# A change to a kernel

A Trainium2 kernel in raw Bass. Each change is traced through the code before it is run; then its result is given, and at the end why.

## The inputs

From the reference program:

~~~python
kernel_name = 'mk_gps_d2_gnn_r32_a1d1ba'
~~~

The reference program's inputs, by name, type and shape:

~~~text
x: float32 [3125, 256]
src: int32 [50000]
dst: int32 [50000]
edge_attr_3: float32 [50000, 3]
L0_gnn_W: float32 [256, 256]
L0_gnn_a_src: float32 [8, 32]
L0_gnn_a_dst: float32 [8, 32]
L0_gnn_edge_W: float32 [256, 3]
L0_gnn_edge_b: float32 [256]
L0_gnn_bias: float32 [256]
L0_mix_wq: float32 [256, 256]
L0_mix_wk: float32 [256, 256]
L0_mix_wv: float32 [256, 256]
L0_mix_wo: float32 [256, 256]
L0_mix_bo: float32 [256]
L0_mix_ln_k_g: float32 [64]
L0_mix_ln_k_b: float32 [64]
L0_mix_ln_v_g: float32 [64]
L0_mix_ln_v_b: float32 [64]
L0_ffn_gate_w: float32 [256, 8]
L0_ffn_gate_b: float32 [8]
L0_ffn_w1: float32 [8, 256, 1024]
L0_ffn_b1: float32 [8, 1024]
L0_ffn_w2: float32 [8, 1024, 256]
L0_ffn_b2: float32 [8, 256]
L1_gnn_W1: float32 [256, 512]
L1_gnn_att_src1: float32 [4, 128]
L1_gnn_att_dst1: float32 [4, 128]
L1_gnn_b1: float32 [512]
L1_gnn_W2: float32 [512, 256]
L1_gnn_att_src2: float32 [1, 256]
L1_gnn_att_dst2: float32 [1, 256]
L1_gnn_b2: float32 [256]
L1_mix_W_qkv: float32 [256, 384]
L1_mix_W_out: float32 [128, 256]
L1_mix_b_out: float32 [256]
L1_ffn_router_w: float32 [32, 256]
L1_ffn_router_b: float32 [32]
L1_ffn_W1: float32 [32, 256, 64]
L1_ffn_b1: float32 [32, 64]
L1_ffn_W2: float32 [32, 64, 256]
L1_ffn_b2: float32 [32, 256]
~~~

## The kernel

This version passes the check below. Parts that the changes do not touch are left out, as marked.

~~~python
from contextlib import ExitStack
import concourse.bass as bass
from concourse import mybir
F32 = mybir.dt.float32
BF16 = mybir.dt.bfloat16
I32 = mybir.dt.int32
FP8 = mybir.dt.float8e4
ALU = mybir.AluOpType
ACT = mybir.ActivationFunctionType
AX = mybir.AxisListType.X
P = 128
N = 3125
D = 256
E = 50000
NT = -(-N // P)
NLAST = N - (NT - 1) * P
NPAD = NT * P
U = 5
EB = 256
NB = -(-E // EB)
W = NB + NT - 1
SUB = EB // P
WS = W * SUB
WC = 2
WP = W // WC
# ... lines 26 to 28 left out
H0, DH0 = 8, 32
MH, MD = 4, 64
# ... lines 31 to 39 left out
ROW0 = H0 * (DH0 + 1)
# ... lines 41 to 48 left out
    def sbuf(self, name, shape, dt=F32):
        return self.stack.enter_context(self.nc.sbuf_tensor(name, shape, dt))
# ... lines 51 to 58 left out
    def sem(self, name):
        s = self.nc.alloc_semaphore(f"{self.name}_{name}")
        self.sems.append(s)
        return s
    def sem_sw(self, name):
        return self.nc.alloc_semaphore(f"{self.name}_{name}")
    def sbuf(self, name, shape, dt=F32):
        return self.stack.enter_context(self.nc.sbuf_tensor(f"{self.name}_{name}", shape, dt))
# ... lines 67 to 81 left out
def split3(step, out, value, rest):
    dve = step.engine
    step(dve.tensor_copy(out[0], value))
    step(dve.tensor_tensor(rest[0], value, out[0], ALU.subtract))
    step(dve.tensor_copy(out[1], rest[0]))
    step(dve.tensor_tensor(rest[1], rest[0], out[1], ALU.subtract))
    step(dve.tensor_copy(out[2], rest[1]))
def aligned(engine, first, last):
    return engine.bass.Fori(first, last, engines=[engine.engine], head_slot={engine.engine: 0})
class Steps:
    def __init__(self, engine, sem):
        self.engine, self.sem, self.n = engine, sem, 0
# ... lines 94 to 97 left out
def edge_items(prog, K, x, dst):
    with Stage(prog, "items") as st:
# ... lines 100 to 123 left out
        attr_parts = K.arena_b[0:WP, 3072:3072 + WC * 10 * EB // 2].bitcast(BF16).rearrange("p (c k e) -> p c k e", c=WC, k=10)
# ... lines 125 to 152 left out
        s_rows = st.sem("rows")
# ... lines 154 to 157 left out
        s_turn = st.sem("turn")
# ... lines 159 to 166 left out
        def _(sp):
# ... lines 168 to 184 left out
            planes = K.edge_rows.rearrange("g (m a e) -> (g m) a e", m=2, a=2)
# ... lines 186 to 200 left out
        def _(pool):
# ... lines 202 to 214 left out
            for c in range(WC):
                at = [bass.IndirectOffsetOnAxis(ap=b_col[:, c, a:a + 1], axis=0) for a in range(3)]
                pool.indirect_dma_start(gdst[:, c, :], None, K.dst_s, at[0]).then_inc(s_gather, 16)
                pool.indirect_dma_start(gsrc[:, c, :], None, K.src_s, at[0]).then_inc(s_gather, 16)
                for a in range(3):
                    pool.indirect_dma_start(gattr[:, c, a, :], None, K.attr_s, at[a]).then_inc(s_gather, 16)
            pool.wait_ge(s_gather, 16 * 5 * WC)
        @block.vector
        def _(dve):
# ... lines 224 to 237 left out
            dve.sem_inc(s_count, 1)
# ... lines 239 to 298 left out
def layer_norm(prog, K, name):
    with Stage(prog, name) as st:
# ... lines 301 to 307 left out
        s_xn, s_turn, s_free = st.sem("xn"), st.sem("turn"), st.sem("free")
# ... lines 309 to 337 left out
        def _(act):
            act.wait_ge(s_mom, 7)
            act.activation(std[:, :], var[:, :], ACT.Sqrt, bias=K.eps[:, 0:1]).then_inc(s_std, 1)
            with act.Fori(0, NT // U) as i:
                for j in range(U):
                    t = i * U + j
                    act.wait_ge(s_turn, t + 1)
                    act.activation(K.xn_t[:, :, bass.ds(t * P, P)], ps[:, j, 0:2, :], ACT.Copy).then_inc(s_free, 1)
# ... lines 346 to 353 left out
def order_edges(prog, K, A):
    SLOTS = NB * EB
    L = SLOTS // P
    dst = A["dst"].rearrange("b e -> (b e)")
    with Stage(prog, "order") as st:
        here = K.xn[:, 0:2, :].rearrange("p t d -> p (t d)")[:, 0:L].bitcast(I32)
        after = K.xn[:, 2:4, :].rearrange("p t d -> p (t d)")[:, 0:L].bitcast(I32)
# ... lines 361 to 367 left out
        attr = st.sbuf("attr", [P, 3])
        bits = st.sbuf("bits", [P, 1], I32)
        digit = st.sbuf("digit", [P, 1])
        hot = st.sbuf("hot", [P, P])
# ... lines 372 to 378 left out
        planes = K.arena_a[:, 5 * L:10 * L].rearrange("p (a j) -> p a j", a=5)
# ... lines 380 to 383 left out
        s_read, s_sent, s_load, s_store = (st.sem_sw(n) for n in ("read", "sent", "load", "store"))
        s_hot, s_mm, s_used, s_rank, s_step, s_split = (st.sem(n) for n in ("hot", "mm", "used", "rank", "step", "split"))
        block = st.block()
        @block.sync
        def _(sp):
# ... lines 389 to 394 left out
            sp.dma_start(K.attr_s, A["attr"]).then_inc(s_copy, 16)
            sp.wait_ge(s_copy, 48)
        @block.gpsimd
        def _(pool):
# ... lines 399 to 405 left out
            with pool.If(unsorted > 0):
                pool.wait_ge(s_copy, 48)
                for turn, (pi, ai, po, ao) in enumerate(((A["pair"], A["attr_rows"], K.pair_a, K.attr_a),
                                                         (K.pair_a, K.attr_a, K.pair_b, K.attr_b))):
                    with pool.Fori(0, L) as b:
                        pool.wait_ge(s_used, 2 * L * turn + b + 1)
                        pool.nop(nofuse=True)
                        pool.dma_start(pair[:, :], pi[bass.ds(b * P, P), :]).then_inc(s_read, 16)
                    with pool.Fori(0, L) as b:
                        pool.wait_ge(s_used, 2 * L * turn + L + b + 1)
                        pool.nop(nofuse=True)
                        pool.dma_start(pair[:, :], pi[bass.ds(b * P, P), :]).then_inc(s_read, 16)
                        pool.dma_start(attr[:, :], ai[bass.ds(b * P, P), :]).then_inc(s_load, 16)
                        pool.wait_ge(s_rank, L * turn + b + 1)
                        pool.wait_ge(s_load, 16 * (L * turn + b + 1))
                        pool.nop(nofuse=True)
                        at = bass.IndirectOffsetOnAxis(ap=rank[:, 0:1], axis=0)
                        pool.indirect_dma_start(po, at, pair[:, :], None).then_inc(s_sent, 16)
                        pool.indirect_dma_start(ao, at, attr[:, :], None).then_inc(s_sent, 16)
                        pool.wait_ge(s_sent, 32 * (L * turn + b + 1))
                        pool.nop(nofuse=True).then_inc(s_step, 1)
                pool.dma_start(pairs, K.pair_b.rearrange("(p j) a -> p j a", p=P)).then_inc(s_load, 16)
                pool.dma_start(attrs, K.attr_b.rearrange("(p j) a -> p j a", p=P)).then_inc(s_load, 16)
                pool.wait_ge(s_split, 5)
                for a, out in enumerate((K.src_s, K.dst_s)):
                    pool.dma_start(out.rearrange("b e -> (b e)").rearrange("(p j) -> p j", p=P), planes[:, a, :].bitcast(I32)).then_inc(s_store, 16)
                for a in range(3):
                    pool.dma_start(K.attr_s[a * NB:(a + 1) * NB, :].rearrange("b e -> (b e)").rearrange("(p j) -> p j", p=P),
                                   planes[:, 2 + a, :]).then_inc(s_store, 16)
# ... lines 435 to 437 left out
        def _(pe):
# ... lines 439 to 443 left out
            with pe.If(unsorted > 0):
                with pe.Fori(0, 4 * L) as b:
                    pe.wait_ge(s_hot, b + 1)
                    pe.matmul(ps_b[:, :], lhsT=tri[:, :], rhs=hot[:, :], start=True, stop=True)
                    pe.matmul(ps_n[:, :], lhsT=ones[:, :], rhs=hot[:, :], start=True, stop=True).then_inc(s_mm, 1)
            pe.nop(nofuse=True)
        @block.vector
        def _(dve):
# ... lines 452 to 459 left out
            with dve.If(unsorted > 0):
                def one_hot(turn, b, n):
# ... lines 462 to 469 left out
                    dve.tensor_scalar(hot[:, :], digit_id[:, :], digit[:, 0:1], None, ALU.is_equal).then_inc(s_hot, 1)
                    dve.wait_ge(s_mm, n + 1)
                dve.sem_inc(s_used, 1)
                for turn in range(2):
                    dve.memset(count[:, :], 0.0)
                    dve.drain()
                    with dve.Fori(0, L) as b:
# ... lines 477 to 480 left out
                        dve.nop(nofuse=True).then_inc(s_used, 1)
# ... lines 482 to 485 left out
                    with dve.Fori(0, L) as b:
# ... lines 487 to 490 left out
                        dve.tensor_tensor(spread[:, :], spread[:, :], hot[:, :], ALU.mult)
# ... lines 492 to 497 left out
                        dve.nop(nofuse=True).then_inc(s_used, 1)
                dve.wait_ge(s_load, 16 * (2 * L + 2))
                for a in range(2):
                    dve.tensor_copy(planes[:, a, :].bitcast(I32), pairs[:, :, a]).then_inc(s_split, 1)
                for a in range(3):
                    dve.tensor_copy(planes[:, 2 + a, :], attrs[:, :, a]).then_inc(s_split, 1)
                dve.wait_ge(s_split, 5)
            dve.nop(nofuse=True)
def load_rows(sp, sem, dst, rows):
    return sp.dma_start(dst, rows.partition_broadcast(P).rearrange("p a d -> p (a d)")).then_inc(sem, 16)
def project_l0(prog, K, A):
    R = DH0 + 1
    with Stage(prog, "proj0") as st:
# ... lines 511 to 520 left out
        groups = U * 2 * MH
        gsum = st.sbuf("gsum", [P, groups])
        gmean = st.sbuf("gmean", [P, groups])
        gsq = st.sbuf("gsq", [P, groups])
        gstd = st.sbuf("gstd", [P, groups])
        grstd = st.sbuf("grstd", [P, groups])
# ... lines 527 to 540 left out
        def _(sp):
# ... lines 542 to 553 left out
            with sp.Fori(0, NT) as t:
                sp.wait_ge(s_hout, t + 1)
                sp.dma_start(K.table0[bass.ds(t * P, P), 0:ROW0], K.tab0[:, t, :]).then_inc(s_table, 16)
            sp.wait_ge(s_adout, NT)
            sp.dma_start(K.table0[:, ROW0:ROW0 + H0].rearrange("(t p) h -> p t h", p=P), K.att_n[:, :, 0:H0]).then_inc(s_table, 16)
            sp.wait_ge(s_table, 16 * (NT + 1))
        @block.gpsimd
        def _(pool):
            st.clear_stale(pool)
            pool.memset(K.tab0[:, :, :].rearrange("p t (h r) -> p (t h) r", r=R)[:, :, DH0:R], 1.0).then_inc(s_ones, 1)
# ... lines 564 to 609 left out
        def _(act):
            def tile_out(t):
                act.wait_ge(s_h, t + 1)
                act.activation(K.tab0[:, t, :].rearrange("p (h r) -> p h r", r=R)[:, :, 0:DH0],
                               ps_h[:, t % 2, 0:D].rearrange("p (h d) -> p h d", d=DH0), ACT.Copy).then_inc(s_hout, 1)
                act.activation(K.att_n[:, t, :], ps_h[:, t % 2, D:D + 2 * H0], ACT.Copy).then_inc(s_adout, 1)
                act.wait_ge(s_kv, t + 1)
                act.activation(kv[:, t, :], ps_kv[:, t % 2, :], ACT.Copy).then_inc(s_kvout, 1)
# ... lines 618 to 627 left out
        def _(dve):
# ... lines 629 to 634 left out
            for a, tmp in ((0, att_w), (1, att_w2)):
                step(dve.tensor_tensor(tmp[:, :, :], w[:, :, 0:D], att[:, a, :].unsqueeze(1).broadcast_to([P, 2, D]), ALU.mult))
                dve.tensor_reduce(w[:, :, D + a * H0:D + (a + 1) * H0], tmp[:, :, :].rearrange("p k (h d) -> p k h d", h=H0),
                                  AX, ALU.add).then_inc(s_wa, 1)
            for c in range(NT // U):
                part = kv[:, c * U:(c + 1) * U, :].rearrange("p t (g d) -> p (t g) d", d=MD)
                dve.wait_ge(s_kvout, (c + 1) * U)
                step(dve.tensor_reduce(gsum[:, :], part, AX, ALU.add))
                step(dve.tensor_scalar(gmean[:, :], gsum[:, :], 1.0 / MD, None, ALU.mult))
                dve.tensor_tensor(part, part, gmean[:, :].unsqueeze(2).broadcast_to([P, groups, MD]), ALU.subtract).then_inc(s_cen, 1)
                dve.wait_ge(s_sq, c + 1)
                dve.tensor_reduce(gsq[:, :], square[:, :, :].rearrange("p t (g d) -> p (t g) d", d=MD), AX, ALU.add).then_inc(s_var, 1)
                dve.wait_ge(s_std, c + 1)
                step(dve.reciprocal(grstd[:, :], gstd[:, :]))
                dve.tensor_tensor(part, part, grstd[:, :].unsqueeze(2).broadcast_to([P, groups, MD]), ALU.mult).then_inc(s_norm, 1)
            step(dve.memset(kv_t[:, :, :], 0.0))
            dve.wait_ge(s_c, 1)
            for h in range(2):
                ins = dve.tensor_scalar(kv_t[h * MD:(h + 1) * MD, :, h * MD:(h + 1) * MD],
                                        ps_c[h * MD:(h + 1) * MD, :, h * MD:(h + 1) * MD], 1.0 / N, None, ALU.mult)
            ins.then_inc(s_bd, 1)
            dve.wait_ge(s_kvo, 1)
            dve.tensor_copy(kvo[:, :, :], ps_m[:, :, 0:D]).then_inc(s_kvos, 1)
            dve.wait_ge(s_m, 1)
            dve.tensor_copy(K.mix[:, :, :], ps_c[:, :, 0:D]).then_inc(s_kvos, 1)
            dve.wait_ge(s_kvos, 2)
# ... lines 661 to 675 stand in the diff
        enc_w = st.sbuf("enc_w", [R, D])
        enc_rest = st.sbuf("enc_rest", [R, 2, D])
# ... lines 678 to 755 stand in the diff
                        for s in range(SUB):
                            for c in range(3):
                                ins = pe.matmul(ps_hd[:, m, s, 0:D + H], lhsT=hot[:, q, edges[s]],
                                                rhs=near[:, window, c, :], start=(c == 0), stop=(c == 2))
# ... lines 760 to 801 stand in the diff
                g = i * Q + q
                dve.wait_ge(s_load[q], 32 * (i + 1))
                dve.wait_ge(s_hd, G * g + G)
                dve.tensor_scalar(hot[:, q, :], rel[:, q, :], K.iota_part[:, 0:1], None, ALU.is_equal).then_inc(s_hot, 1)
# ... lines 806 to 820 stand in the diff
                    if q + 2 < Q:
                        one_hot(i, q + 2)
                    elif not tail:
# ... lines 824 to 831 stand in the diff
            for c in range(2):
                for u in range(NT // U):
# ... lines 834 to 840 stand in the diff
            step(dve.tensor_scalar(part_is[:, 2:3], K.iota_part[0:R, :], float(2 * R // 3), None, ALU.is_ge))
            step(dve.tensor_tensor(part_is[:, 1:2], part_is[:, 0:1], part_is[:, 2:3], ALU.add))
            step(dve.tensor_scalar(part_is[:, 1:2], part_is[:, 1:2], -1.0, 1.0, ALU.mult, ALU.add))
            step(dve.tensor_scalar(enc_rows[:, :], enc_parts[:, 0, :], part_is[:, 0:1], None, ALU.mult))
# ... lines 845 to 856 stand in the diff
            turned = flat[:, 0:WS * H].rearrange("p (j c h) -> p j c h", c=C, h=H)
            view = al.rearrange("p (c j) h -> p j c h", c=C)
            for c in range(C):
# ... lines 860 to 867 stand in the diff
        q = n % Q
        if n >= Q:
            pool.wait_ge(s_free[q], 16 * (n // Q))
        for s in range(SUB):
            pool.indirect_dma_start(rows[:, q, s, :], None, table,
                                    bass.IndirectOffsetOnAxis(ap=K.src_col[:, w * SUB + s:w * SUB + s + 1], axis=0)).then_inc(K.gath[q], 16)
def store_rows(queue, K, kept, first, rows, count, s_free):
    Q = rows.shape[1]
    for n in range(count):
        q = n % Q
        queue.wait_ge(K.gath[q], K.gathered[q] + 16 * SUB * (n // Q + 1))
        queue.dma_start(kept[(first + n) * EB:(first + n + 1) * EB, :].rearrange("(s p) r -> p s r", p=P),
                        rows[:, q, :, :]).then_inc(s_free[q], 16)
    for q in range(Q):
        queue.wait_ge(s_free[q], 16 * len(range(q, count, Q)))
def count_gathered(K, n, Q):
    for q in range(Q):
        K.gathered[q] += 16 * SUB * len(range(q, n, Q))
def edge_scores_l1(prog, K, name, H, C, RW, table, kept):
    with Stage(prog, name) as st:
        G, Q, QL = 2, 5, 10
        GS = G * SUB
        T3 = NT + 3
        al = K.al[:, 0:WS * H].rearrange("p (s h) -> p s h", h=H)
        flat = K.xn[:, :, :].rearrange("p t d -> p (t d)")
        hot_bits = st.sbuf("hot", [P, QL, G * EB], BF16)
        hot = hot_bits[:, :, :].bitcast(FP8).rearrange("p q (m a e) -> p q m a e", m=G, a=2)
        spare = K.arena_a[:, K.arena_a.shape[1] - WS * T3 // 2:] if H == 1 else K.arena_b[:, 0:WS * T3 // 2]
        pick = spare.bitcast(BF16).rearrange("p (k n) -> p k n", n=T3)
        at = WS * H1
        prod = flat[:, at:at + Q * GS * H * T3].rearrange("p (q k n) -> p q k n", q=Q, k=GS)
        at += Q * GS * H1 * T3
        near = flat[:, at:at + W * H * 3 // 2].bitcast(BF16).rearrange("p (w h c) -> p w h c", h=H, c=3)
        src_terms = st.sbuf("src_terms", [P, 3, H, NT], BF16)
        dst_t = st.sbuf("dst_t", [NT, H, P])
        is_window = st.sbuf("is_window", [NT, W])
        rest = st.sbuf("rest", [P, 2, H, NT])
        near_rest = K.arena_a[:, 0:2 * H * W].rearrange("p (r h w) -> p r h w", r=2, h=H)
        held = K.arena_a[:, 2 * H * W:2 * H * W + KQ * SUB * RW].rearrange("p (q s r) -> p q s r", q=KQ, s=SUB)
# ... lines 907 to 909 left out
        s_load = [st.sem(f"load{q}") for q in range(QL)]
        s_pick = [st.sem(f"pick{c}") for c in range(2)]
        s_free = [st.sem(f"free{q}") for q in range(KQ)]
        s_terms, s_turn, s_near, s_mm, s_prod, s_red, s_fin = (
            st.sem(n) for n in ("terms", "turn", "near", "mm", "prod", "red", "fin"))
        turns = W // (G * QL)
# ... lines 916 to 918 left out
        def _(sp):
            with aligned(sp, 0, turns) as i:
                for q in range(QL):
                    g = i * QL + q
                    sp.wait_ge(s_mm, g + 1)
                    sp.dma_start(hot_bits[:, q, :], K.hots[bass.ds(g * P, P), :]).then_inc(s_load[q], 16)
        @block.scalar
        def _(act):
            first = QL * GS
            act.dma_start(pick[:, 0:first, :].rearrange("p k n -> p (k n)"), K.picks[:, 0:first * T3]).then_inc(s_pick[0], 16)
            act.dma_start(pick[:, first:, :].rearrange("p k n -> p (k n)"), K.picks[:, first * T3:]).then_inc(s_pick[1], 16)
            store_rows(act, K, kept, 0, held, early, s_free)
# ... lines 931 to 935 left out
        def _(pe):
            pe.sem_inc(s_mm, QL)
            for h in range(H):
                ins = pe.transpose(ps_t[0:NT, h * P:(h + 1) * P], K.att_n[:, :, H + h], K.ident[:, :])
            ins.then_inc(s_turn, 1)
            pe.wait_ge(s_terms, 2)
            for h in range(H):
                ins = pe.matmul(ps_n[:, h // 2, (h % 2) * W:(h % 2 + 1) * W], lhsT=dst_t[:, h, :], rhs=is_window[:, :], start=True, stop=True)
            ins.then_inc(s_near, 1)
            pe.wait_ge(s_terms, 12)
            for g in range(W // G):
                    q = g % QL
                    pe.wait_ge(s_load[q], 16 * (g // QL + 1))
                    pe.wait_ge(s_prod, g + 1)
                    for m in range(G):
                        for s in range(SUB):
                            k = m * SUB + s
                            at_k = ps[:, q % Q, k * H * T3:(k + 1) * H * T3].rearrange("p (h t) -> p h t", t=T3)
                            for c in range(3):
                                pe.matmul(at_k[:, :, 0:NT], lhsT=hot[:, q, m, 1, s * P:(s + 1) * P],
                                          rhs=src_terms[:, c, :, :], start=(c == 0), stop=(c == 2))
                            ins = pe.matmul(at_k[:, :, NT:T3], lhsT=hot[:, q, m, 0, s * P:(s + 1) * P],
                                            rhs=near[:, g * G + m, :, :], start=True, stop=True)
                    ins.then_inc(s_mm, 1)
        @block.vector
        def _(dve):
            def mask(i, q):
                g = i * QL + q
                dve.wait_ge(s_mm, g + 1 + QL)
                dve.wait_ge(s_red, g + 1)
                dve.tensor_tensor(prod[:, q % Q, :, :].rearrange("p k (h t) -> p k h t", t=T3), ps[:, q % Q, 0:GS * H * T3].rearrange("p (k h t) -> p k h t", k=GS, t=T3),
                                  pick[:, bass.ds(g * GS, GS), :].unsqueeze(2).broadcast_to([P, GS, H, T3]), ALU.mult).then_inc(s_prod, 1)
            def total(i, q):
                g = i * QL + q
                dve.wait_ge(s_prod, g + 1 + Q)
                dve.tensor_reduce(al[:, bass.ds(g * GS, GS), :].rearrange("p k h -> p (k h)") if H == 1 else al[:, bass.ds(g * GS, GS), :],
                                  prod[:, q % Q, :, :].rearrange("p k (h t) -> p (k h) t", t=T3) if H == 1 else prod[:, q % Q, :, :].rearrange("p k (h t) -> p k h t", t=T3),
                                  AX, ALU.add).then_inc(s_red, 1)
            def turn(i, head=False):
                for q in range(QL):
                    mask(i, q)
                    if q:
                        total(i, q - 1)
                    elif not head:
                        total(i - 1, QL - 1)
            step = Steps(dve, s_terms)
# ... lines 982 to 984 left out
            split3(step, [src_terms[:, c, :, :] for c in range(3)], K.att_n[:, :, 0:H].rearrange("p t h -> p h t"), [rest[:, r, :, :] for r in range(2)])
            dve.wait_ge(s_near, 1)
            if H == 1:
                split3(step, [near[:, :, 0, c] for c in range(3)], ps_n[:, 0, 0:W], [near_rest[:, r, 0, :] for r in range(2)])
            else:
                split3(step, [near[:, :, :, c].rearrange("p w (b a) -> p b a w", a=2) for c in range(3)],
                       ps_n[:, :, 0:2 * W].rearrange("p b (a w) -> p b a w", a=2),
                       [near_rest[:, r, :, :].rearrange("p (b a) w -> p b a w", a=2) for r in range(2)])
            for s in (s_prod, s_red):
                dve.sem_inc(s, Q)
# ... lines 995 to 997 left out
            with aligned(dve, 0, turns - 1) as i:
                turn(i + 1)
            total(turns - 1, QL - 1)
            dve.wait_ge(s_red, W // G + Q)
            turned = flat[:, 0:WS * H].rearrange("p (j c h) -> p j c h", c=C, h=H)
            view = al.rearrange("p (c j) h -> p j c h", c=C)
            for c in range(C):
                ins = dve.scalar_tensor_tensor(turned[:, :, c, :], view[:, :, c, :], NEG_SLOPE, view[:, :, c, :], ALU.mult, ALU.max)
            ins.then_inc(s_fin, 1)
            dve.wait_ge(s_fin, 1)
        count_gathered(K, early, KQ)
def segment_softmax(prog, K, name, H, C, keep_max=None, RW=0, table=None, kept=None):
    J = WS // C
    R, L = C * H, J * P
    G = min(4, 512 // P)
    with Stage(prog, name) as st:
        al = K.al[:, 0:WS * H].rearrange("p (s h) -> p s h", h=H)
        turn = K.xn[:, :, :].rearrange("p t d -> p (t d)")[:, 0:WS * H]
# ... lines 1016 to 1018 left out
        run = st.sbuf("run", [R, L]) if H == 1 else K.arena_b[0:R, 0:L]
# ... lines 1020 to 1028 left out
        turns = J // G
# ... lines 1030 to 1035 left out
        def _(sp):
            for pen, rows in ((pen_p, K.pen_prev), (pen_n, K.pen_next)):
                sp.dma_start(pen,
                             bass.AP(tensor=rows.tensor, offset=0, ap=[[L, C], [0, H], [1, L]])).then_inc(s_pen, 16)
            if late:
                store_rows(sp, K, kept, early, held, late, s_free)
# ... lines 1042 to 1082 left out
        def _(act):
            for g in range(turns):
                act.wait_ge(s_turn, g + 1)
                act.activation(score[:, g * G * P:(g + 1) * G * P], ps_in[0:R, g % 2, 0:G * P], ACT.Copy).then_inc(s_score, 1)
            act.wait_ge(s_diff, 1)
            act.activation(score[:, :], score[:, :], ACT.Exp).then_inc(s_exp, 1)
            def put(out, b):
                act.activation(out, ps_in[:, b % 2, 0:G * R].rearrange("p (j c h) -> p c j h", j=G, h=H), ACT.Copy).then_inc(s_out, 1)
# ... lines 1091 to 1093 left out
            if keep_max is not None:
                kept = keep_max.rearrange("p (c j) h -> p c j h", j=J)
# ... lines 1096 to 1098 left out
                act.activation(keep_max[:, :, H], K.last_col[:, :], ACT.Copy).then_inc(s_out, 1)
# ... lines 1100 to 1135 left out
def aggregate(prog, K, name, H, RW, table, kept, acc, extra):
# ... lines 1137 to 1139 left out
    with Stage(prog, name) as st:
        U2, QH, J = 4, 5, J1
# ... lines 1142 to 1144 left out
        al = K.al[:, 0:WS * H].rearrange("p (s h) -> p s h", h=H)
        xn = K.xn[:, :, :].rearrange("p t d -> p (t d)")
# ... lines 1147 to 1150 left out
        hot = st.sbuf("hot", [P, QH, SUB, P])
        ps = st.psum("ps", [P, U2, B, 512])
        s_gath, gathered = K.gath, list(K.gathered)
# ... lines 1154 to 1156 left out
        rows, landed = {}, {}
# ... lines 1158 to 1166 left out
        def _(sp):
            for n, w in enumerate(STAGED):
                if n >= QS:
                    sp.wait_ge(s_sum, STAGED[n - QS] + 1)
                sp.dma_start(rows[w][:, :, 0:RW], kept[n * EB:(n + 1) * EB, :].rearrange("(s p) r -> p s r", p=P)).then_inc(s_rows[n % QS], 16)
        @block.gpsimd
        def _(pool):
# ... lines 1174 to 1177 left out
            for n, w in enumerate(direct):
                if n >= QD:
                    pool.wait_ge(s_sum, direct[n - QD] + 1)
                for s in range(SUB):
                    pool.indirect_dma_start(rows[w][:, s, 0:RW], None, table,
                                            bass.IndirectOffsetOnAxis(ap=K.src_col[:, w * SUB + s:w * SUB + s + 1], axis=0)).then_inc(s_gath[n % QD], 16)
        @block.scalar
        def _(act):
            for w in range(W):
                act.wait_ge(*landed[w][0:2])
                act.activation(rows[w][:, :, RW:RW + X], extra[:, w * SUB:(w + 1) * SUB, :], ACT.Copy).then_inc(s_act, 1)
# ... lines 1189 to 1194 left out
        def _(pe):
            if B * part > RW + X:
                pe.wait_ge(s_pad, QD + QS)
            for w in range(W):
# ... lines 1199 to 1201 left out
                if w >= U2:
                    pe.wait_ge(s_acc, w - U2 + 2)
# ... lines 1204 to 1209 left out
        def _(dve):
            def message(i, j):
                w = i * J + j
                dve.tensor_tensor(hot[:, j % QH, :, :], K.iota_row[:, :].unsqueeze(1).broadcast_to([P, SUB, P]),
                                  K.rel_col[:, bass.ds(w * SUB, SUB)].unsqueeze(2).broadcast_to([P, SUB, P]), ALU.is_equal).then_inc(s_ready, 1)
# ... lines 1215 to 1219 left out
            def add(i, j):
# ... lines 1221 to 1225 left out
                dve.tensor_tensor(out, out, ps[:, j % U2, :, 0:part], ALU.add).then_inc(s_acc, 1)
# ... lines 1227 to 1238 left out
            dve.wait_ge(s_acc, W + 1)
        for q in range(QD):
            K.gathered[q] += 16 * SUB * (len(direct) // QD)
def aggregate_l0(prog, K):
    H, acc, blank = H0, K.acc0, K.slots1
    R = DH0 + 1
    with Stage(prog, "sum0") as st:
        Q, U2 = 5, 4
        J = Q * U2
        AHEAD = 2
        al = K.al[:, 0:WS * H].rearrange("p (s h) -> p s h", h=H)
        rows = st.sbuf("rows", [P, Q, SUB, ROW0])
        hot = st.sbuf("hot", [P, Q, SUB, P])
        away = st.sbuf("away", [P, 2, SUB, P])
        one = st.sbuf("one", [P, 1])
# ... lines 1254 to 1258 left out
        s_one, s_away, s_hot, s_msg0, s_msg1, s_sum, s_acc = (st.sem(n) for n in ("one", "away", "hot", "msg0", "msg1", "sum", "acc"))
        turns = W // J
        block = st.block()
        @block.sync
        def _(sp):
            with aligned(sp, 0, turns) as i:
                for j in range(J):
                    w, q = i * J + j, j % Q
                    sp.wait_ge(s_sum, w + 1)
                    sp.dma_start(rows[:, q, :, :], K.edge_h0[bass.ds(w * EB, EB), :].rearrange("(s p) r -> p s r", p=P)).then_inc(s_rows[q], 16)
        @block.scalar
        def _(act):
# ... lines 1271 to 1273 left out
            def distance(i, j):
                w = i * J + j
                act.wait_ge(s_hot, w + 1)
# ... lines 1277 to 1279 left out
            def one_hot(i, j):
# ... lines 1281 to 1283 left out
                act.activation(hot[:, q, :, :], away[:, j % 2, :, :], ACT.Relu, bias=one[:, 0:1], scale=-1.0).then_inc(s_hot, 1)
            act.sem_inc(s_hot, 2)
            act.wait_ge(s_one, 1)
# ... lines 1287 to 1308 left out
        def _(pe):
            pe.sem_inc(s_sum, Q)
# ... lines 1311 to 1351 left out
    R = DH0 + 1
# ... lines 1353 to 1410 left out
def route_l0(prog, K, A):
    FAR = 1.0e6
    with Stage(prog, "route0") as st:
# ... lines 1414 to 1419 left out
        logits, tmp, hot, before, placed = (st.sbuf(n, [P, NT, E0]) for n in ("logits", "tmp", "hot", "before", "placed"))
        total, upto = st.sbuf("total", [P, NT, E0]), st.sbuf("upto", [P, NT, E0])
        best, pick, esum, prob, place, kept, slot, far, away = (
# ... lines 1423 to 1425 left out
        s_w, s_const, s_logits, s_dve, s_hot, s_count = (st.sem(n) for n in ("w", "const", "logits", "dve", "hot", "count"))
# ... lines 1427 to 1452 left out
        def _(pe):
# ... lines 1454 to 1460 left out
            flat = hot[:, :, :].rearrange("p t e -> p (t e)")
# ... lines 1462 to 1503 left out
def experts_l0(prog, K, A):
# ... lines 1505 to 1507 left out
    with Stage(prog, "moe0") as st:
# ... lines 1509 to 1511 left out
        rows = [a[:, at + e * M * D:at + (e + 1) * M * D].rearrange("p (m d) -> p m d", m=M) for e in range(2)]
# ... lines 1513 to 1520 left out
        T3, QR, LAG = NT + 3, 8, 3
# ... lines 1522 to 1525 left out
        hot = hot_bits.bitcast(FP8)
        groups = W // 2
# ... lines 1528 to 1530 left out
        s_pick, s_picks, s_hot = st.sem("pick"), st.sem_sw("picks"), st.sem("hot")
# ... lines 1532 to 1537 left out
        def _(sp):
            sp.dma_start(b1[:, :], A["f0_b1"]).then_inc(s_b, 16)
            load_rows(sp, s_b, b2[:, :, :].rearrange("p e d -> p (e d)"), A["f0_b2"])
            def load(e, j):
                sp.dma_start(rows[j][:, 0:M - 1, :], K.slots[bass.ds(e * CAP, (M - 1) * P), :].rearrange("(m p) d -> p m d", p=P)).then_inc(s_in[j], 16)
                sp.dma_start(rows[j][0:size[-1], M - 1, :], K.slots[bass.ds(e * CAP + (M - 1) * P, size[-1]), :]).then_inc(s_in[j], 16)
# ... lines 1544 to 1665 left out
def project_l1(prog, K, A):
    R = DH1 + 1
    with Stage(prog, "proj1") as st:
# ... lines 1669 to 1675 left out
        s_w, s_wa, s_dve, s_one, s_h, s_a, s_row, s_att = (st.sem(n) for n in ("w", "wa", "dve", "one", "h", "a", "row", "att"))
# ... lines 1677 to 1729 left out
def linear_attention_l1(prog, K, A):
    KD = LH * LD
    with Stage(prog, "mix1") as st:
# ... lines 1733 to 1739 left out
        G = -(-N // 512)
# ... lines 1741 to 1855 left out
def middle_l1(prog, K, A):
    R = DH1 + 1
    HW = H1 * DH1
    with Stage(prog, "mid1") as st:
# ... lines 1860 to 1876 left out
        s_one, s_weights = st.sem("one"), st.sem("weights")
# ... lines 1878 to 2034 left out
def route_l1(prog, K, A):
    with Stage(prog, "route1") as st:
        shape = [P, NT, E1]
        WIDE = NT * E1
# ... lines 2039 to 2044 left out
        logits, tmp, hot, total = (K.al[:, k * WIDE:(k + 1) * WIDE].rearrange("p (t e) -> p t e", e=E1) for k in range(4))
        upto, before, placed = (K.arena_b[:, k * WIDE:(k + 1) * WIDE].rearrange("p (t e) -> p t e", e=E1) for k in range(3))
# ... lines 2047 to 2050 left out
        which = st.sbuf("which", [P, T1])
        ps_l = st.psum("ps_l", [P, 2, 512])
        ps_c = st.psum("ps_c", [P, 2, 2, 512])
        s_w, s_const, s_logits, s_dve, s_hot, s_count, s_slot = (st.sem(n) for n in ("w", "const", "logits", "dve", "hot", "count", "slot"))
# ... lines 2055 to 2075 left out
        def _(pe):
# ... lines 2077 to 2083 left out
            flat = hot.rearrange("p t e -> p (t e)")
# ... lines 2085 to 2123 left out
def experts_l1(prog, K, A):
    with Stage(prog, "moe1") as st:
        Q, U2 = 4, 2
# ... lines 2127 to 2131 left out
        rows, w, xs_t, h_t, y = tile.values()
# ... lines 2133 to 2137 left out
        s_b, s_one, s_t, s_xt, s_h, s_ht, s_y, s_yb = (st.sem(n) for n in ("b", "one", "t", "xt", "h", "ht", "y", "yb"))
        turns = T1 // Q
# ... lines 2140 to 2170 left out
            def turn(i, head=False, tail=False):
                for q in range(Q):
                    if q + 1 < Q:
                        turn_rows(i, q + 1)
                    elif not tail:
                        turn_rows(i + 1, 0)
                    up(i, q)
                    if q:
                        down(i, q - 1)
                    elif not head:
                        down(i - 1, Q - 1)
# ... lines 2182 to 2191 left out
        def _(act):
            def load(i, q):
                j = i * Q + q
                act.wait_ge(s_y, j + 1)
                act.dma_start(rows[:, q, :], K.slots1[bass.ds(j * P, P), :]).then_inc(s_in[q], 16)
# ... lines 2197 to 2200 left out
            def turn(i, tail=False):
                for q in range(Q):
                    j = i * Q + q
                    if q + 2 < Q:
                        load(i, q + 2)
                    elif not tail:
                        load(i + 1, q + 2 - Q)
                    expert = act.value_load(K.expert_at[0:1, bass.ds(j, 1)], min_val=0, max_val=E1 - 1)
                    act.wait_ge(s_h, j + 1 + Q)
                    act.wait_ge(s_y, j + 1)
                    act.activation(h_t[0:F1, q, :], ps_h[0:F1, q % U2, 0:P], ACT.Relu, bias=b1[:, bass.ds(expert, 1)]).then_inc(s_ht, 1)
# ... lines 2212 to 2227 left out
            def turn(i, tail=False):
                for q in range(Q):
                    if q + 1 < Q:
                        turned(i, q + 1)
                    elif not tail:
                        turned(i + 1, 0)
                    if isinstance(i, int) and i * Q + q == 0:
                        continue
                    back = (i, q - 1) if q else (i - 1, Q - 1)
                    result(*back, stored=not (isinstance(i, int) and back[0] == 0))
# ... lines 2238 to 2283 left out
def stages(prog, K, A, out):
# ... lines 2285 to 2299 left out
    for H, C, RW, table, kept, acc in ((H1, C1, H1 * (DH1 + 1), K.table1, K.kept1, K.acc1),
                                       (1, C2, D + 1, K.table2, K.kept2, K.acc2)):
        keep = K.al[:, WS * H:WS * (2 * H + 1)].rearrange("p (s h) -> p s h", h=H + 1)
# ... lines 2303 to 2314 left out
def build(nc, A, out):
    with ExitStack() as stack:
        prog = Program(nc, stack)
        K = Keep()
        K.x = prog.sbuf("x", [P, NT, D])
        K.xn = prog.sbuf("xn", [P, NT, D])
        K.xn_t = prog.sbuf("xn_t", [P, 2, NPAD])
        K.ident = prog.sbuf("ident", [P, P])
        K.iota_row = prog.sbuf("iota_row", [P, P])
        K.iota_part = prog.sbuf("iota_part", [P, 1])
        K.eps = prog.sbuf("eps", [P, 1])
        K.src_col = prog.sbuf("src_col", [P, WS], I32)
        K.rel_col = prog.sbuf("rel_col", [P, WS])
        K.last_col = prog.sbuf("last_col", [P, WS])
        K.hi_col = prog.sbuf("hi_col", [P, WS], BF16)
        K.window = prog.sbuf("window", [P, W], I32)
        K.src_s = prog.dram("src_s", [NB, EB], I32)
        K.dst_s = prog.dram("dst_s", [NB, EB], I32)
        K.attr_s = prog.dram("attr_s", [3 * NB, EB])
        K.pair_a, K.pair_b = (prog.dram(f"pair_{n}", [NB * EB, 2], I32) for n in "ab")
        K.attr_a, K.attr_b = (prog.dram(f"attr_{n}", [NB * EB, 3]) for n in "ab")
        K.slots1 = prog.dram("slots1", [T1 * P, D])
        K.y_slots1 = prog.dram("y_slots1", [T1 * P, D])
        K.expert_at = prog.sbuf("expert_at", [P, T1], I32)
        K.slots = prog.dram("slots", [E0 * CAP, D])
        K.key_flat = prog.dram("key_flat", [WS * P + 2])
        K.attr_parts = prog.dram("attr_parts", [ENC_ROWS // 3, W * EB], BF16)
        K.edge_rows = prog.dram("edge_rows", [W // 2, 2 * 2 * EB], BF16)
        K.pen_prev = prog.dram("pen_prev", [WS * P])
        K.pen_next = prog.dram("pen_next", [WS * P])
        K.table0 = prog.dram("table0", [NPAD, ROW0 + H0])
        K.edge_h0 = prog.dram("edge_h0", [W * EB, ROW0])
        K.arena_a = prog.sbuf("arena_a", [P, NT * 526])
        K.arena_b = prog.sbuf("arena_b", [P, NT * H0 * (DH0 + 1)])
        K.tab0 = K.arena_b[:, :].rearrange("p (t r) -> p t r", t=NT)
        K.acc0 = K.arena_a[:, 0:NT * H0 * (DH0 + 1)].rearrange("p (t r) -> p t r", t=NT)
        K.al = prog.sbuf("al", [P, WS * (2 * H1 + 1)])
        K.slot_to = prog.sbuf("slot_to", [P, NT], I32)
        K.slot_from = prog.sbuf("slot_from", [P, NT], I32)
        K.gate = prog.sbuf("gate", [P, NT])
        K.y_slots = prog.dram("y_slots", [E0 * CAP, D])
        K.table1 = prog.dram("table1", [NPAD, H1 * (DH1 + 1)])
        K.table2 = prog.dram("table2", [NPAD, D + 1])
        K.hots = prog.dram("hots", [W // 2 * P, 2 * EB], BF16)
        K.picks = prog.dram("picks", [P, WS * (NT + 3)], BF16)
        K.kept1 = prog.dram("kept1", [len(STAGED) * EB, H1 * (DH1 + 1)])
        K.kept2 = prog.dram("kept2", [len(STAGED) * EB, D + 1])
        width = H1 * (DH1 + 1) + H1 + 1
        K.acc1 = K.arena_a[:, 0:NT * (width + width % 2)].rearrange("p (t c) -> p t c", t=NT)
        K.acc2 = K.arena_a[:, 0:NT * (D + 3)].rearrange("p (t c) -> p t c", t=NT)
        K.tab2 = K.arena_b[:, 0:NT * (D + 1)].rearrange("p (t c) -> p t c", t=NT)
        K.att_n = prog.sbuf("att_n", [P, NT, 2 * H0])
        K.mix = prog.sbuf("mix", [P, 2, D])
        K.gath = [nc.alloc_semaphore(f"gath{q}") for q in range(8)]
        K.gathered = [0] * 8
# ... lines 2370 to 2417 left out
~~~

## The check

Each version is built for the chip and then run in the instruction-level simulator with its race detector on. The run must end, and the outputs must be finite and agree with the reference within bounds. A version can fail by a data race, a semaphore race, a deadlock, NaN or inf, wrong values, a read of memory that it has not written, or a refusal by the build. The simulator fills memory that was never written with NaN and refuses most reads of bytes that still belong to an earlier tile.

## Change 1, to the kernel above

~~~diff
--- before.py
+++ after.py
@@ -661,15 +661,16 @@
 def edge_scores_l0(prog, K, A):
     H, C = H0, C0
     with Stage(prog, "score0") as st:
-        G, Q, U2 = 2, 5, 2
+        G, Q, U2, QR = 2, 5, 2, 6
         GS = G * SUB
         R = ENC_ROWS
         al = K.al[:, 0:WS * H].rearrange("p (s h) -> p s h", h=H)
         near = K.arena_a[:, 0:NT * 3 * (D + H) // 2].bitcast(BF16).rearrange("p (t c d) -> p t c d", t=NT, c=3)
+        near_h = [near[:, :, c, :].rearrange("p t (h r) -> p t h r", h=H) for c in range(3)]
         flat = K.xn[:, :, :].rearrange("p t d -> p (t d)")
         al2 = flat[:, 0:WS * H].rearrange("p (s h) -> p s h", h=H)
-        enc = flat[:, WS * H:WS * H + U2 * SUB * D].rearrange("p (u n) -> p u n", u=U2)
-        prod = flat[:, WS * H + U2 * SUB * D:WS * H + 2 * U2 * SUB * D].rearrange("p (u n) -> p u n", u=U2)
+        enc = flat[:, WS * H:WS * H + U2 * SUB * ROW0].rearrange("p (u n) -> p u n", u=U2)
+        prod = flat[:, WS * H + U2 * SUB * ROW0:WS * H + 2 * U2 * SUB * ROW0].rearrange("p (u n) -> p u n", u=U2)
         rel = st.sbuf("rel", [P, Q, G * EB], BF16)
         hot = st.sbuf("hot", [P, Q, G * EB], BF16)
         attr = st.sbuf("attr", [R, Q, G * EB], BF16)
@@ -678,78 +679,75 @@
         enc_parts = st.sbuf("enc_parts", [R, 3, D], BF16)
         enc_rows = st.sbuf("enc_rows", [R, D], BF16)
         part_is = st.sbuf("part_is", [R, 3])
-        rows = K.arena_b[:, 0:Q * GS * (ROW0 + H)].rearrange("p (q k r) -> p q k r", q=Q, k=GS)
-        idx = st.sbuf("idx", [P, Q, GS], I32)
+        rows = K.arena_b[:, 0:QR * GS * (ROW0 + H)].rearrange("p (q k r) -> p q k r", q=QR, k=GS)
         rest = st.sbuf("rest", [P, 2, NT, H])
         ps_en = st.psum("ps_en", [P, U2, 512])
         ps_hd = st.psum("ps_hd", [P, U2, SUB, 512])
         s_load = [st.sem(f"load{q}") for q in range(Q)]
         s_gath, gathered = K.gath, list(K.gathered)
-        s_hot, s_al, s_fin, s_idx, s_terms, s_encw, s_en, s_hd, s_enc, s_prod, s_red = (
-            st.sem(n) for n in ("hot", "al", "fin", "idx", "terms", "encw", "en", "hd", "enc", "prod", "red"))
+        s_hot, s_fin, s_copied, s_one, s_terms, s_encw, s_en, s_hd, s_enc, s_prod, s_red = (
+            st.sem(n) for n in ("hot", "fin", "copied", "one", "terms", "encw", "en", "hd", "enc", "prod", "red"))
         s_round, s_rest = st.sem("round"), st.sem("rest")
-        s_kept = [st.sem(f"kept{q}") for q in range(Q)]
+        s_kept = [st.sem(f"kept{q}") for q in range(QR)]
         h = K.tab0[:, :, :].rearrange("p t (h r) -> p t h r", h=H)[:, :, :, 0:DH0]
-        by_head = [near[:, :, c, 0:D].rearrange("p t (h d) -> p t h d", h=H) for c in range(3)]
+        by_head = [near_h[c][:, :, :, 0:DH0] for c in range(3)]
         h_rest = flat[:, 0:NT * D].rearrange("p (t h d) -> p t h d", t=NT, h=H)
         turns = W // (G * Q)
+        groups = turns * Q
+        LATE = 2
         block = st.block()
         @block.sync
         def _(sp):
-            def load(i, q):
-                g = i * Q + q
-                sp.wait_ge(s_hot, g + 1)
-                planes = K.edge_rows[bass.ds(g, 1), :].rearrange("g (m a e) -> g m a e", m=G, a=2)[:, :, 0, :]
+            def load(g):
+                q = g % Q
+                if g >= Q:
+                    sp.wait_ge(s_hot, g - Q + 1)
+                    sp.wait_ge(s_en, G * (g - Q + 1))
+                planes = K.edge_rows[g:g + 1, :].rearrange("g (m a e) -> g m a e", m=G, a=2)[:, :, 0, :]
                 sp.dma_start(rel[:, q, :].rearrange("p (m e) -> p m e", m=G),
                              planes.partition_broadcast(P).rearrange("p g m e -> p (g m) e")).then_inc(s_load[q], 16)
-            def keep(i, q):
-                g = i * Q + q
-                sp.wait_ge(s_gath[q], gathered[q] + 16 * GS * (i + 1))
-                sp.dma_start(K.edge_h0[bass.ds(g * GS * P, GS * P), :].rearrange("(k p) r -> p k r", p=P),
+                sp.dma_start(attr[:, q, :], bass.AP(tensor=K.attr_parts.tensor, offset=g * (G * EB), ap=[[0, 3], [W * EB, R // 3], [1, G * EB]])).then_inc(s_load[q], 16)
+            def keep(g):
+                q = g % QR
+                sp.wait_ge(s_gath[q], gathered[q] + 16 * GS * (g // QR + 1))
+                sp.dma_start(K.edge_h0[g * GS * P:(g + 1) * GS * P, :].rearrange("(k p) r -> p k r", p=P),
                              rows[:, q, :, 0:ROW0]).then_inc(s_kept[q], 16)
             sp.dma_start(enc_w[:, :], A["g0_enc"]).then_inc(s_encw, 16)
-            for q in range(Q):
-                sp.sem_inc(s_kept[q], 16)
-            for q in range(Q):
-                load(0, q)
-            keep(0, 0)
-            with aligned(sp, 1, turns) as i:
-                for q in range(Q):
-                    load(i, q)
-                    if q + 1 < Q:
-                        keep(i - 1, q + 1)
-                    else:
-                        keep(i, 0)
-            for q in range(1, Q):
-                keep(turns - 1, q)
-            for q in range(Q):
-                sp.wait_ge(s_kept[q], 16 * (turns + 1))
+            for g in range(Q):
+                load(g)
+            for g in range(groups):
+                keep(g)
+                if g + Q < groups:
+                    load(g + Q)
+            for q in range(QR):
+                sp.wait_ge(s_kept[q], 16 * len(range(q, groups, QR)))
         @block.gpsimd
         def _(pool):
             st.clear_stale(pool)
             pool.wait_ge(s_rest, NT // U)
-            with aligned(pool, 0, turns) as i:
-                for q in range(Q):
-                    pool.wait_ge(s_idx, i * Q + q + 1)
-                    pool.wait_ge(s_kept[q], 16 * (i + 1))
-                    pool.nop(nofuse=True)
-                    for k in range(GS):
-                        pool.indirect_dma_start(rows[:, q, k, :], None, K.table0[:, :],
-                                                bass.IndirectOffsetOnAxis(ap=idx[:, q, k:k + 1], axis=0)).then_inc(s_gath[q], 16)
+            for g in range(groups):
+                q = g % QR
+                if g >= QR:
+                    pool.wait_ge(s_copied, g - QR + 1)
+                    pool.wait_ge(s_kept[q], 16 * (g // QR))
+                for k in range(GS):
+                    pool.indirect_dma_start(rows[:, q, k, :], None, K.table0[:, :],
+                                            bass.IndirectOffsetOnAxis(ap=K.src_col[:, g * GS + k:g * GS + k + 1], axis=0)).then_inc(s_gath[q], 16)
         @block.tensor
         def _(pe):
             pe.sem_inc(s_hd, G * Q)
+            pe.wait_ge(s_one, 1)
             pe.wait_ge(s_terms, SPLITS0)
             pe.wait_ge(s_round, 3 * (NT // U))
             with aligned(pe, 0, turns) as i:
                 for q in range(Q):
                     g = i * Q + q
-                    pe.wait_ge(s_hot, g + 1 + Q)
+                    pe.wait_ge(s_hot, g + 1)
                     for m in range(G):
                         w = g * G + m
                         window = pe.value_load(K.window[0:1, bass.ds(w, 1)], min_val=0, max_val=NT - 1)
                         edges = [slice(m * EB + s * P, m * EB + (s + 1) * P) for s in range(SUB)]
-                        pe.wait_ge(s_al, w + G * Q - 1)
+                        pe.wait_ge(s_prod, w + 1)
                         for s in range(SUB):
                             ins = pe.matmul(ps_en[:, m, s * D:(s + 1) * D], lhsT=attr[:, q, edges[s]], rhs=enc_rows[:, :], start=True, stop=True)
                         ins.then_inc(s_en, 1)
@@ -760,42 +758,28 @@
                         ins.then_inc(s_hd, 1)
         @block.scalar
         def _(act):
-            def sources(i, q):
-                g = i * Q + q
-                act.wait_ge(s_al, G * g + G)
-                act.activation(idx[:, q, :], K.src_col[:, bass.ds(g * GS, GS)], ACT.Copy).then_inc(s_idx, 1)
-            def load_attributes(i, q):
-                g = i * Q + q
-                act.wait_ge(s_hd, G * g + G)
-                act.dma_start(attr[:, q, :], bass.AP(tensor=K.attr_parts.tensor, offset=g * (G * EB), ap=[[0, 3], [W * EB, R // 3], [1, G * EB]])).then_inc(s_load[q], 16)
             def encode(i, q):
                 for m in range(G):
                     w = (i * Q + q) * G + m
                     act.wait_ge(s_en, w + 1)
-                    act.wait_ge(s_prod, w + 1)
-                    act.activation(enc[:, m, :], ps_en[:, m, :], ACT.Relu).then_inc(s_enc, 1)
-            act.sem_inc(s_enc, U2)
-            for q in range(3):
-                sources(0, q)
-                load_attributes(0, q)
+                    act.activation(enc[:, m, :].rearrange("p (k r) -> p k r", r=DH0 + 1)[:, :, 0:DH0],
+                                   ps_en[:, m, :].rearrange("p (k d) -> p k d", d=DH0), ACT.Relu).then_inc(s_enc, 1)
+            def sources(g):
+                q = g % QR
+                act.wait_ge(s_gath[q], gathered[q] + 16 * GS * (g // QR + 1))
+                act.activation(al2[:, g * GS:(g + 1) * GS, :], rows[:, q, :, ROW0:ROW0 + H], ACT.Copy).then_inc(s_copied, 1)
             for c in range(3):
                 for u in range(NT // U):
                     if c:
                         act.wait_ge(s_rest, (c - 1) * (NT // U) + u + 1)
                     t = slice(u * U, (u + 1) * U)
                     act.activation(by_head[c][:, t], (h_rest if c else h)[:, t], ACT.Copy).then_inc(s_round, 1)
-            def turn(i, tail=False):
-                for q in range(Q):
-                    if q + 3 < Q:
-                        sources(i, q + 3)
-                        load_attributes(i, q + 3)
-                    elif not tail:
-                        sources(i + 1, q + 3 - Q)
-                        load_attributes(i + 1, q + 3 - Q)
-                    encode(i, q)
-            with aligned(act, 0, turns - 1) as i:
-                turn(i)
-            turn(turns - 1, tail=True)
+            for g in range(groups):
+                encode(g // Q, g % Q)
+                if g >= LATE:
+                    sources(g - LATE)
+            for g in range(groups - LATE, groups):
+                sources(g)
         @block.vector
         def _(dve):
             def one_hot(i, q):
@@ -806,15 +790,12 @@
             def scores(i, q, m):
                 w = (i * Q + q) * G + m
                 dve.wait_ge(s_hd, w + 1 + G * Q)
-                dve.wait_ge(s_enc, w + 1 + U2)
+                dve.wait_ge(s_enc, w + 1)
                 dve.wait_ge(s_red, w + 1)
                 dve.tensor_tensor(prod[:, m, :].rearrange("p (s d) -> p s d", s=SUB), enc[:, m, :].rearrange("p (s d) -> p s d", s=SUB),
-                                  ps_hd[:, m, :, 0:D], ALU.mult).then_inc(s_prod, 1)
-                dve.wait_ge(s_gath[q], gathered[q] + 16 * GS * (i + 1))
-                dve.tensor_tensor(al2[:, bass.ds(w * SUB, SUB), :], ps_hd[:, m, :, D:D + H],
-                                  rows[:, q, m * SUB:(m + 1) * SUB, ROW0:ROW0 + H], ALU.add).then_inc(s_al, 1)
+                                  ps_hd[:, m, :, 0:ROW0], ALU.mult).then_inc(s_prod, 1)
                 dve.wait_ge(s_prod, w + 1 + U2)
-                dve.tensor_reduce(al[:, bass.ds(w * SUB, SUB), :], prod[:, m, :].rearrange("p (s h d) -> p s h d", s=SUB, d=DH0),
+                dve.tensor_reduce(al[:, bass.ds(w * SUB, SUB), :], prod[:, m, :].rearrange("p (s h r) -> p s h r", s=SUB, h=H),
                                   AX, ALU.add).then_inc(s_red, 1)
             def turn(i, tail=False):
                 for q in range(Q):
@@ -824,8 +805,6 @@
                         one_hot(i + 1, q + 2 - Q)
                     for m in range(G):
                         scores(i, q, m)
-            dve.sem_inc(s_hot, Q)
-            dve.sem_inc(s_al, G * Q)
             dve.sem_inc(s_prod, U2)
             dve.sem_inc(s_red, U2)
             step = Steps(dve, s_terms)
@@ -834,7 +813,7 @@
                     dve.wait_ge(s_round, c * (NT // U) + u + 1)
                     t = slice(u * U, (u + 1) * U)
                     dve.tensor_tensor(h_rest[:, t], (h_rest if c else h)[:, t], by_head[c][:, t], ALU.subtract).then_inc(s_rest, 1)
-            split3(step, [near[:, :, c, D:D + H] for c in range(3)], K.att_n[:, :, H:2 * H], [rest[:, r, :, :] for r in range(2)])
+            split3(step, [near_h[c][:, :, :, DH0] for c in range(3)], K.att_n[:, :, H:2 * H], [rest[:, r, :, :] for r in range(2)])
             dve.wait_ge(s_encw, 16)
             split3(step, [enc_parts[:, c, :] for c in range(3)], enc_w[:, :], [enc_rest[:, r, :] for r in range(2)])
             step(dve.tensor_scalar(part_is[:, 0:1], K.iota_part[0:R, :], float(R // 3), None, ALU.is_lt))
@@ -845,12 +824,14 @@
             for c in (1, 2):
                 step(dve.scalar_tensor_tensor(enc_rows[:, :], enc_parts[:, c, :], part_is[:, c:c + 1], enc_rows[:, :], ALU.mult, ALU.add))
             assert step.n == SPLITS0
+            dve.wait_ge(s_round, 3 * (NT // U))
+            dve.memset(enc.rearrange("p u (k r) -> p (u k) r", r=DH0 + 1)[:, :, DH0:DH0 + 1], 1.0).then_inc(s_one, 1)
             one_hot(0, 0)
             one_hot(0, 1)
             with aligned(dve, 0, turns - 1) as i:
                 turn(i)
             turn(turns - 1, tail=True)
-            dve.wait_ge(s_al, W + G * Q)
+            dve.wait_ge(s_copied, groups)
             dve.wait_ge(s_red, W + U2)
             dve.tensor_tensor(al[:, :, :], al[:, :, :], al2[:, :, :], ALU.add).then_inc(s_fin, 1)
             dve.wait_ge(s_fin, 1)
@@ -860,8 +841,8 @@
                 ins = dve.scalar_tensor_tensor(turned[:, :, c, :], view[:, :, c, :], NEG_SLOPE, view[:, :, c, :], ALU.mult, ALU.max)
             ins.then_inc(s_fin, 1)
             dve.wait_ge(s_fin, 2)
-        for q in range(Q):
-            K.gathered[q] += 16 * GS * turns
+        for q in range(QR):
+            K.gathered[q] += 16 * GS * len(range(q, groups, QR))
 def gather_rows(pool, K, table, rows, windows, s_free):
     Q = rows.shape[1]
     for n, w in enumerate(windows):
~~~

### Trace

**Step 1, the hunks in order.**
- Hunk 1: adds `QR = 6` and `near_h` (each 264-wide row of `near` seen as 8×33). `enc` and `prod` widen from 256 to 264 columns per sub-block, in `flat` (`K.xn`).
- Hunk 2: `rows` gets 6 slots in `arena_b` and `idx` goes. Semaphores `al`, `idx` go, `copied`, `one` come, and `kept` becomes 6. `sp` is unrolled and also loads `attr`. `pool` is unrolled and indexes by `K.src_col`. PE waits on `s_one`, on `s_hot` at g+1 and on `s_prod` at w+1.
- Hunk 3: `act` loses `sources`/`load_attributes` and its priming, writes `enc` with stride 33, and copies source terms from `rows` into `al2`.
- Hunk 4: `scores` multiplies 264 columns, reduces 33 per head, and drops the `al2` add.
- Hunk 5: the primes of `s_hot` and `s_al` go.
- Hunk 6: `split3` targets column `DH0` of `near_h`.
- Hunk 7: a memset puts 1.0 in the spare `enc` columns; the tail waits on `s_copied`.
- Hunk 8: `K.gathered` is updated for 6 slots.

**Step 2, sizes.** NT=25, NB=196, W=220, WS=440, turns=22, groups=110. `near` is 25·3·264/2=9900 of 13150 words. `enc` occupies 3520..4576 and `prod` 4576..5632, inside 6400. `rows` is 6·4·272=6528 of 6600. The `K.gath` list has 8 entries, so slot 5 exists. PSUM stays at 2+4 banks.

**Step 3, arithmetic of the new layout.** Does column order agree on both sides? `by_head[c]` fills r=0..31 of head h, and `near_h[c][:, :, :, DH0]` fills r=32, so all 264 columns of each part are written. The matmul output `ps_hd[:, m, s, 0:D + H]` is therefore ordered h·33+r. `enc[:, m, :]` splits into 528/33=16 groups k=s·8+h, and `ps_en` splits into 16 groups of 32 with the same k. The product, reduced over r through `"p (s h r) -> p s h r"`, gives the dot product plus 1.0 times the destination term. The source term is `rows[..., ROW0:ROW0 + H]`, which `proj0` stored from `K.att_n[:, :, 0:H0]`. The tail adds `al` and `al2`, so the same three terms are summed as before.

**Step 4, the ones.** Can `h_rest`, which covers all 6400 words of `flat`, overwrite or race the memset? The DVE `h_rest` writes raise `s_rest`; act waits for them up to 10 before its c=2 copies. The memset follows `dve.wait_ge(s_round, 3 * (NT // U))`, the 75th copy, so all writes and act reads precede it. PE waits on `s_one`, and every `enc` write by act follows an `s_en`. Act never writes column 32. The view `"p u (k r) -> p (u k) r"` merges because the u stride 528 equals 16·33. DVE's later read follows `s_hd`, which follows PE's wait on `s_one`; that semaphore path matters, since the Trainium skill's VectorE page says a same-engine read after write is not made safe by the drain.

**Step 5, `enc` and PSUM reuse.** Act lost `act.wait_ge(s_prod, w + 1)`. Is slot m still free? `s_prod` starts at 2.
- w=0: PE needs 1, and the prime gives 2.
- w=2: it needs 3, so product 0 is finished.
- w=219: it needs 220, so 218 products, windows 0..217, are finished.

PE writes `ps_en` only then, and act's `s_en >= w+1` follows that matmul, so product w-2 has finished with `enc[m]` and `ps_hd[m]`. `ps_en[m]` was read by encode w-2, which preceded product w-2 through `s_enc >= w-1`. The collision rule is per bank and quadrant: banks for m=0 and m=1 are separate, so PE on one and act or DVE on the other do not meet. The unprimed `s_enc >= w + 1` means exactly encode w complete. `prod[m]` is guarded by `s_red >= w+1` over a prime of 2, and the reduce by `s_prod >= w+3`.

**Step 6, `s_hot` and loads.** The prime of 5 is gone. PE waits g+1, which is one_hot g. `load(g)` for g≥5 waits `s_hot >= g-4`, meaning `rel` of g-5 was read, and `s_en >= 2(g-4)`, meaning both windows' `attr` matmuls of g-5 finished. At g=5 that is 1 and 2; at g=109 it is 105 and 210. Both DMAs give `s_load[q]` 32 per group. For slot 0 the increments towards 64 start after `s_hot >= 1`, and one_hot 0 itself waited for 32, so no partial count of a later load can meet the earlier wait. `hot[q]` reuse still waits `s_hd >= 2g+2` over a prime of 10, so group g-5 is finished.

**Step 7, the gather ring.** The first gathers overwrite `tab0`. `pool.wait_ge(s_rest, NT // U)` is the fifth c=0 subtraction, each of which follows act's copy of the same tiles, so both readers of `h` are finished over all tiles.
- g=6: `s_copied >= 1`, `s_kept[0] >= 16`.
- g=60: `s_copied >= 55`, `s_kept[0] >= 160`, after ten keeps (0..54).
- g=109: slot 1, `s_copied >= 104`, `s_kept[1] >= 288`, after 18 keeps (1..103).

Keep and copy of g wait `gathered[q] + 64*(g//6+1)`. Gathers of g+6 start only after both waiters have passed, so increments cannot mix. `s_kept[q]` for g rises only after gather g, which is after pool's wait. The final `sp` waits are 16·19 for q=0,1 and 16·18 for q=2..5, and `K.gathered` uses the same counts. The offset `src_col[:, g*4+k]` is int32 and static, the form `gather_rows` uses; it reaches column 439.

**Step 8, `al2`.** Act writes words 0..3519 first after encode(2). PE's start required `s_round` 75, so act's reads of `h_rest` are complete, and DVE's writes precede through `s_rest`. The Trainium skill lets ScalarE read and write SBUF; shapes are [128,4,8] both sides. DVE adds after `s_copied >= 110`, and `turned` overwrites only after `s_fin`. Sources run for 0..107 in the loop and 108,109 after it, making 110.

**Step 9, can it deadlock?** `sp` does keep(n) before load(n+5). Load n needs gather n-5, and that needs copy n-11 and keep n-11. One_hot(n+2), issued before scores n, needs load(n+2), hence gather n-3 and PE groups up to n-3. Those need products only of earlier groups, already passed in DVE order. Act's encode(n) needs sources(n-3), hence gather n-3, hence copy and keep n-9. Every chain descends. At the start, PE waits for `s_one`, which needs act's copies and DVE only, neither waiting on PE.

**Step 10, leftovers.** No wait on `s_al` or `s_idx` remains in the printed stage. The removed `pool.nop` stood between waits and a gather inside a loop; the static form in `gather_rows` has none. Whether a left-out stage keeps something live in words 5440..6528 of `arena_b` is not shown; the same span is part of `tab0`, whose lower tiles were already overwritten here.

**Step 11, weighing.** No fault was found. The riskiest new access is act's unguarded write of `enc[m]`; it is closed through PE by `pe.wait_ge(s_prod, w + 1)` ahead of the matmul that raises `s_en`. The residual risk lies in unseen lines. The forecast is a pass.

Verdict before the run: it passes the check (chance of passing: 89 in 100).

### Result

The version passed the check. It also gave the right result on a Trainium2 chip.

## Why change 1 passed

A near version failed with a data race:

~~~text
RaceCondition: Single-core race (core 0)
WRITE(xn) without proper synchronization with prior op READ(xn) which is Activation instruction #134, but this WRITE is only synchronized with Activation instructions through #131.
Prior Instruction I-4316 : ACT Activation wait:S[score0_rest]>=8 out=[dt.bfloat16@arena_a_set+8448:[[26300, 128], [792, 5], [33, 8], [1, 32]]] in=[dt.float32@xn_set+2560:[[6400, 128], [1, 1280]], 0, 1, 0] func=ActivationFunctionType.Copy  update:S[score0_round]++1
Current Instruction I-5040 : DVE Memset wait:S[score0_terms]>=17 out=[dt.float32@xn_set+3552:[[6400, 128], [33, 32]]] mode=Const constant=1065353216  update:S[score0_one]++1
~~~

From that version to this one:

~~~diff
--- before.py
+++ after.py
@@ -825,4 +825,5 @@
                 step(dve.scalar_tensor_tensor(enc_rows[:, :], enc_parts[:, c, :], part_is[:, c:c + 1], enc_rows[:, :], ALU.mult, ALU.add))
             assert step.n == SPLITS0
+            dve.wait_ge(s_round, 3 * (NT // U))
             dve.memset(enc.rearrange("p u (k r) -> p (u k) r", r=DH0 + 1)[:, :, DH0:DH0 + 1], 1.0).then_inc(s_one, 1)
             one_hot(0, 0)
~~~

The easiest place to break is the new `dve.memset(enc...` of 1.0. `enc` starts at word 3520 of `flat`, and `h_rest` covers words 0 to 6399 of the same buffer during the rounding.

In the near version the memset waits only for `score0_terms` at 17. DVE's own waits on `s_round` reach 10, for c=0 and c=1, so nothing orders it after act's c=2 copies, which read `h_rest`. The message names one: the copy waiting for `score0_rest` at 8 (c=2, u=2) reads words 2560 to 3839. The memset writes every 33rd word from 3552 to 4575. It could put 1.0 over a remainder still to be rounded into `near`.

The added `dve.wait_ge(s_round, 3 * (NT // U))` waits for 15, the last of the 15 copies. The rule, from the message, is that a write must be synchronised with earlier reads of the same bytes on another engine.

The other reuses hold too. `pe.wait_ge(s_prod, w + 1)` with a prime of 2 keeps `enc` and PSUM slots apart, and the gather ring waits for both `s_copied` and `s_kept`.

The trace in hindsight. The forecast was right. Step 4 decided it: it asked whether the memset meets `h_rest` and closed that with the added wait, the only line by which the near version differs.

Step 4 is false in "the 75th copy": `3 * (NT // U)` is 3·5 = 15. Step 8 repeats it in "`s_round` 75"; the value is 15. The order both steps claim still holds, since 15 is all of act's rounding copies. Step 9 is also too narrow in saying that `s_one` needs "act's copies and DVE only": DVE passes `dve.wait_ge(s_encw, 16)` before the memset, so it also needs `sp`'s first DMA. That DMA waits on nothing in this stage, so no cycle arises.

Step 11 ranked act's write of `enc[m]` as riskiest; the near run shows the memset was the exposed access. Step 10 rested on left-out lines about `arena_b`; the result settles that doubt, and the chip run gave right values.

To carry over. When an initialising write moves into a buffer that earlier served as scratch, find the last reader of the scratch on every engine and check that the write is ordered after that reader, as here by a wait for its final count, not for a count that covers only earlier passes.
